# A change to a kernel

A Trainium2 kernel in raw Bass. Each change is traced through the code before it is run; then its result is given, and at the end why.

## The inputs

From the reference program:

~~~python
kernel_name = 'mk_macaron_d4_jaxref_r8_d0d5e8'
~~~

The reference program's inputs, by name, type and shape:

~~~text
L0_attn_src: float32 [16, 256, 128]
L0_attn_Wq: float32 [128, 128]
L0_attn_bq: float32 [128]
L0_attn_Wk: float32 [128, 128]
L0_attn_bk: float32 [128]
L0_attn_Wv: float32 [128, 128]
L0_attn_bv: float32 [128]
L0_attn_Wo: float32 [128, 128]
L0_attn_bo: float32 [128]
L0_ffn_wg: float32 [64, 128]
L0_ffn_shared_w1: float32 [768, 128]
L0_ffn_shared_w2: float32 [128, 384]
L0_ffn_expert_w1: float32 [64, 768, 128]
L0_ffn_expert_w2: float32 [64, 128, 384]
L1_attn_in_W: float32 [128, 128]
L1_attn_in_b: float32 [128]
L1_attn_log_dt: float32 [128]
L1_attn_C: float32 [128, 32, 2]
L1_attn_log_A_real: float32 [128, 32]
L1_attn_A_imag: float32 [128, 32]
L1_attn_D_skip: float32 [128]
L1_attn_glu_W: float32 [256, 128]
L1_attn_glu_b: float32 [256]
L1_attn_out_W: float32 [128, 128]
L1_attn_out_b: float32 [128]
L1_ffn_U1: float32 [128, 32]
L1_ffn_V1: float32 [32, 512]
L1_ffn_b1: float32 [512]
L1_ffn_U2: float32 [512, 32]
L1_ffn_V2: float32 [32, 128]
L1_ffn_b2: float32 [128]
L2_attn_Wq: float32 [128, 128]
L2_attn_Wk: float32 [128, 128]
L2_attn_Wv: float32 [128, 128]
L2_attn_Wo: float32 [128, 128]
L2_attn_global_token_indices: int32 [16]
L2_ffn_W1: float32 [512, 128]
L2_ffn_b1: float32 [512]
L2_ffn_W2: float32 [128, 512]
L2_ffn_b2: float32 [128]
L3_attn_ln_w: float32 [128]
L3_attn_ln_b: float32 [128]
L3_attn_in_proj_w: float32 [512, 128]
L3_attn_conv_w: float32 [256, 1, 4]
L3_attn_conv_b: float32 [256]
L3_attn_x_proj_w: float32 [40, 256]
L3_attn_dt_proj_w: float32 [256, 8]
L3_attn_dt_proj_b: float32 [256]
L3_attn_A_log: float32 [256, 16]
L3_attn_D: float32 [256]
L3_attn_out_proj_w: float32 [128, 256]
L3_ffn_qw: float32 [128, 128]
L3_ffn_qb: float32 [128]
L3_ffn_kw: float32 [128, 32]
L3_ffn_kb: float32 [32]
L3_ffn_vw: float32 [128, 32]
L3_ffn_vb: float32 [32]
L3_ffn_ow: float32 [128, 128]
L3_ffn_ob: float32 [128]
L3_ffn_gate_w: float32 [128, 8]
L3_ffn_w1: float32 [8, 128, 256]
L3_ffn_w2: float32 [8, 256, 128]
L3_ffn_norm1_w: float32 [128]
L3_ffn_norm2_w: float32 [128]
~~~

## The kernel

This version passes the check below. Parts that the changes do not touch are left out, as marked.

~~~python
from contextlib import ExitStack
import concourse.bass as bass
from concourse import mybir
F32 = mybir.dt.float32
BF16 = mybir.dt.bfloat16
U32 = mybir.dt.uint32
I32 = mybir.dt.int32
ALU = mybir.AluOpType
ACT = mybir.ActivationFunctionType
AX_X = mybir.AxisListType.X
P = 128
D = 128
TOKENS = 4096
SEQ = 256
# ... lines 15 to 17 left out
GT = TPG * P
# ... lines 19 to 24 left out
TABLES = 2
FAR = 65536.0
TABLE = TOKENS + DUMPS * SUB
class Phase:
    left = []
    def __init__(self, nc, name):
        self.nc, self.name, self.ctx, self.sems = nc, name, ExitStack(), []
# ... lines 32 to 37 left out
    def sb(self, name, shape, dt=F32):
        return self.ctx.enter_context(self.nc.sbuf_tensor(f"{self.name}_{name}", shape, dt))
    def bank(self, name, dt=F32):
        return self.ctx.enter_context(self.nc.psum_tensor(f"{self.name}_{name}", [P, 512], dt))
    def pair(self, name):
        return self.ctx.enter_context(self.nc.psum_tensor(f"{self.name}_{name}", [P, 1024], F32))
# ... lines 44 to 86 left out
def keep_clock(nc, c, bank, n):
    for _ in range(n):
        nc.tensor.matmul(bank[:, 0:P], c.ident[:, :], c.ident[:, :], start=True, stop=True)
# ... lines 90 to 94 left out
class Rsqrt:
    def __init__(self, ph, c, name, n, y=None):
        self.nc, self.mark = ph.nc, c.mark_g
        self.v, self.t = (ph.sb(f"{name}_{s}", [P, n]) for s in "vt")
        self.y = ph.sb(f"{name}_y", [P, n]) if y is None else y
        self.seeding, self.seeded, self.newton, self.solved = (
            ph.sem(f"{name}_{s}") for s in ("seeding", "seeded", "newton", "solved"))
# ... lines 102 to 137 left out
class Carried:
    def __init__(self, sb):
        self.mv, self.y = sb("carried_mv", [P, TILES, 2]), sb("carried_y", [P, TILES])
        self.roots, self.done = 0, frozenset()
# ... lines 142 to 145 left out
class Following:
    def __init__(self, ph, c, calls, roots):
        self.nc, self.c, self.calls, self.roots = ph.nc, c, calls, roots
        c.carried.roots, c.carried.done = roots, frozenset(t for call in calls for t in call)
        self.st = ph.sb("nx_st", [P, 2, len(calls[0]), 6])
        self.rsqrt = Rsqrt(ph, c, "nx", roots, y=c.carried.y[:, 0:roots])
        self.stats, self.moments = ph.sem("nx_stats"), ph.sem("nx_moments")
# ... lines 153 to 172 left out
class Norms:
    def __init__(self, ph, c, first_tiles):
        roots, done = c.carried.take()
        self.nc, self.x = ph.nc, c.x
        self.ready = roots > 0
        self.head = roots or first_tiles
        self.mv = c.carried.mv if roots else ph.sb("mv", [P, TILES, 2])
        self.y = c.carried.y if roots else ph.sb("ln_y", [P, TILES])
        self.todo = [t for t in range(self.head) if not roots], [t for t in range(self.head, TILES) if t not in done]
        self.rsqrt = [None if roots else Rsqrt(ph, c, "ln0", self.head, y=self.y[:, 0:self.head]),
                      Rsqrt(ph, c, "ln1", TILES - self.head, y=self.y[:, self.head:TILES])]
        self.st = ph.sb("st", [P, TILES, 6])
        self.stats, self.moments = ph.sem("stats"), ph.sem("moments")
# ... lines 186 to 219 left out
class Front:
    def __init__(self, ph, c, x, perm=None, norm=True, late=False):
        nc = ph.nc
        self.nc, self.c, self.x, self.norm, self.late = nc, c, x, norm, late
        self.perm = perm if perm is not None else c.ident
        self.xn = [ph.sb(f"xn{i}", [P, TPG, D]) for i in range(2)]
        self.xnT = [ph.sb(f"xnT{i}", [P, GT]) for i in range(2)]
        self.bank = ph.bank("front")
        self.norms = Norms(ph, c, TPG) if norm else None
        self.rows_ready = ph.sem("rows_ready")
        self.turned = ph.sem("turned")
        self.xnT_ready = ph.sem("xnT_ready")
# ... lines 232 to 338 left out
class Ternary:
    MAGIC = 1.5 * 2.0 ** 23
    MADE = 12
    def __init__(self, nc, ctx):
        self.nc, self.made = nc, False
        self.w1 = ctx.enter_context(nc.sbuf_tensor("ternary_w1", [P, 512], F32))
        self.w2 = ctx.enter_context(nc.sbuf_tensor("ternary_w2", [P, 4, D], F32))
# ... lines 346 to 648 left out
class RoutingApart:
    E, K, CAP = 8, 2, 1280
    DEPTH, LATE = 4, 4
    PER = 16 * TPG * K
    def __init__(self, ph, c, m, source, bank):
        E, K = self.E, self.K
        self.nc, self.c, self.m, self.source, self.bank = ph.nc, c, m, source, bank
        self.wg = ph.sb("wg", [P, E])
        self.row = [ph.sb(f"row{i}", [P, TPG, m.R]) for i in range(self.DEPTH)]
        self.idx = [ph.sb(f"idx{i}", [P, TPG * K], U32) for i in range(self.DEPTH)]
        self.xT = [ph.sb(f"xT{i}", [P, GT]) for i in range(2)]
        self.read = [ph.sb(f"read{i}", [P, 2, TPG, E]) for i in range(2)]
        self.first_slot = ph.sb("first_slot", [P, E])
        self.gates, self.slot, self.over = (ph.sb(n, [P, TPG, E]) for n in ("gates", "slot", "over"))
        self.top, self.topi, self.topf = ph.sb("top", [P, TPG, 8]), ph.sb("topi", [P, TPG, 8], U32), ph.sb("topf", [P, TPG * K])
        self.slotf, self.total = ph.sb("slotf", [P, TPG * K]), ph.sb("total", [P, TPG])
        self.hot, self.pick = [ph.sb(f"hot{i}", [P, TPG * K, E]) for i in range(2)], ph.sb("pick", [P, TPG * K, E])
        self.mask = ph.sb("mask", [P, TPG, E], BF16)
        self.before = [ph.sb(f"before{i}", [P, TPG, E], BF16) for i in range(2)]
        (self.gate_in, self.consts, self.scaled, self.row_ready, self.fronted, self.xT_ready, self.made, self.copied,
         self.e_ready, self.steps, self.masked, self.before_ready, self.weighed, self.idx_ready, self.rows_free) = (
            ph.sem(n) for n in ("gate_in", "rconsts", "src_ready", "row_ready", "fronted", "xT_ready", "lr_made", "lr_copied",
                                "re_ready", "rsteps", "masked", "before_ready", "weighed", "idx_ready", "rows_free"))
        self.sent = [ph.sem(f"sent{i}") for i in range(2)]
        self.count = 0
        self.paced_until = TILES // 2
# ... lines 675 to 681 left out
        return sum(self.group(a, 5) is not None or self.ranked(a) is not None for a in range(b))
# ... lines 683 to 772 left out
    def dve_choose(self, v, n):
# ... lines 774 to 779 left out
        with self.nc.allow_low_precision("zeros and ones, counts up to 32"):
            V.tensor_tensor(self.mask[:, :, :], h4[:, :, 0, :], h4[:, :, 1, :], ALU.add).then_inc(self.masked, 1)
# ... lines 782 to 784 left out
            for t in range(TPG):
                nxt = self.before[u][:, t + 1, :] if t + 1 < TPG else self.before[1 - u][:, 0, :]
                ins = V.tensor_tensor(nxt, self.before[u][:, t, :], self.mask[:, t, :], ALU.add)
# ... lines 788 to 825 left out
    def pe_front(self, pe, n):
        pe.wait_ge(self.scaled, TPG * (n + 1))
        for t in range(TPG):
            ins = self.nc.tensor.transpose(self.bank[:, t * P:(t + 1) * P], self.source[:, TPG * n + t, :], self.c.ident[:, :])
        ins.then_inc(self.fronted, 1)
    def pe_choose(self, pe, lg, rk):
# ... lines 832 to 839 left out
        if rk is not None:
# ... lines 841 to 843 left out
            ins = self.nc.tensor.matmul(self.bank[:, w:2 * w], self.c.below_b[:, :],
                                        self.mask[:, :, :].rearrange("p t e -> p (t e)"), start=False, stop=True)
        ins.then_inc(self.made, 1)
    def pe(self, pe, b):
        if self.group(b, 5) is not None or self.ranked(b) is not None:
            self.pe_choose(pe, self.group(b, 5), self.ranked(b))
        elif self.group(b, 4) is not None:
            self.pe_front(pe, self.group(b, 4))
    def pe_read(self, pe, b):
# ... lines 853 to 856 left out
        elif self.group(b, 4) is not None:
            pe.wait_ge(self.xT_ready, self.group(b, 4) + 1)
    def pe_turned(self, pe, b):
        if self.ranked(b) is not None and self.group(b, 4) is not None:
            pe.wait_ge(self.xT_ready, self.group(b, 4) + 1)
    AFTER = 5
class FullAttention:
    NB, SUBS, LEAD, NX = 16, 8, 14, 7
    DK = 8
    def __init__(self, ph, c, wq, wk, wv, wo, bq=None, bk=None, bv=None, bo=None, addend=None, kept=None):
        def ring(name, n, shape, dt=F32):
            return [ph.sb(f"{name}{i}", shape, dt) for i in range(n)]
        self.nc, self.c, self.ph = ph.nc, c, ph
        self.wq, self.wk, self.wv, self.wo, self.bq, self.bk, self.bv, self.bo = wq, wk, wv, wo, bq, bk, bv, bo
        self.addend, self.kept = addend, kept
        self.LAG, self.NP = (3, 12) if kept is None else (5, 16)
        T = 2 * P
        self.norms = Norms(ph, c, 2)
        self.shift = ph.sb("shift", [P, TILES])
        self.xn, self.xnT = ring("xn", 2, [P, 2, D]), ph.sb("xnT", [P, T])
        self.xb = ring("xb", self.NX, [P, 2, D]) if bo is not None else None
        self.qkT = ring("qkT", 2, [P, 2, T])
        self.qk = ring("qk", 4, [P, 4, 2, T])
        self.va = ring("va", 4, [P, 2, 16, 32])
        self.mx, self.mxT = ring("mx", 3, [P, 2, 16]), ring("mxT", 2, [16, T])
        self.none = ph.sb("none", [16, T])
        self.pT = ring("pT", self.NP, [P, 512])
        self.oU, self.rz = ph.sb("oU", [P, 512]), ph.sb("rz", [P, 16, 2])
        self.on, self.oT = ph.sb("on", [P, T]), ph.sb("oT", [P, T])
        self.junk = ph.sb("junk", [P, 4, T]) if addend is not None else None
        self.sb_ = [ph.bank(f"s{i}") for i in range(3)]
        self.eb = [ph.bank(f"e{i}") for i in range(3)]
        self.acc, self.pb = ph.bank("acc"), ph.bank("misc")
        self.first_made = ph.sem("first_made")
        (self.made, self.shift_ready, self.rows, self.xb_ready, self.turned, self.xnT_ready, self.qk_done,
         self.qkT_ready, self.qk_in, self.v_done, self.v_ready) = (
            ph.sem(s) for s in ("made", "shift_ready", "rows", "xb_ready", "turned", "xnT_ready", "qk_done",
                                "qkT_ready", "qk_in", "v_done", "v_ready"))
        (self.s_done, self.mx_ready, self.mt_done, self.mt_ready, self.mx_in, self.e_done,
         self.p_ready, self.hidden, self.p_late, self.cut_g, self.pv_done, self.acc_read, self.t_done, self.rz_ready, self.on_ready, self.back_done,
         self.oT_ready, self.out_done, self.finished) = (
            ph.sem(s) for s in ("s_done", "mx_ready", "mt_done", "mt_ready", "mx_in", "e_done",
                                "p_ready", "hidden", "p_late", "cut_g", "pv_done", "acc_read", "t_done", "rz_ready", "on_ready", "back_done",
                                "oT_ready", "out_done", "finished"))
    r = None
    def blocks(self):
        return range(-4, self.NB + (self.r.AFTER if self.r else 1))
# ... lines 904 to 907 left out
    def real(self, b):
        return 0 <= b < self.NB
    def inside(self, f):
        return 0 <= f < 16 * self.NB
# ... lines 912 to 915 left out
    def late(self, f):
        return 16 * self.NB - 2 * self.LEAD <= f < 16 * self.NB
    def prob_bank(self, f):
        if not self.late(f):
            return self.eb[f % 3]
        t = f - (16 * self.NB - 2 * self.LEAD)
        return (self.sb_[(16 * self.NB + t) % 3] if t % 6 < 3 else self.eb[f % 3])
# ... lines 923 to 940 left out
    def pool_residual(self, g, n):
# ... lines 942 to 944 left out
        self.nc.gpsimd.tensor_tensor(self.xb[n % self.NX][:, :, :], self.xn[n % 2][:, :, :],
                                     self.bo[:, :].unsqueeze(1).to_broadcast([P, 2, D]), ALU.add
                                     ).then_inc(self.xb_ready, 1)
    HALF_FROM = 229
    def on_vector(self, f):
        return self.kept is not None and (f % 8 == 1 or f >= self.HALF_FROM and f % 2 == 1)
    def by_vector(self, f):
        return (min(f, self.HALF_FROM) + 6) // 8 + max(0, f - self.HALF_FROM + 1) // 2
    def pool_cut(self, g, f):
        if not self.on_vector(f):
            g.wait_ge(self.p_ready, f + 1 - self.by_vector(f))
            t = self.pT[f % self.NP][:, :].bitcast(I32).rearrange("p (h s) -> p h s", h=2)
            self.nc.gpsimd.tensor_tensor(t, t, self.kept[:, f // 8 % 2, :].unsqueeze(1).to_broadcast([P, 2, 2 * P]),
                                         ALU.mult).then_inc(self.cut_g, 1)
    def dve_hide(self, v, f):
# ... lines 960 to 962 left out
        self.nc.vector.tensor_tensor(self.pT[f % self.NP][:, :].rearrange("p (h s) -> p h s", h=2),
                                     self.prob_bank(f)[:, :].rearrange("p (h s) -> p h s", h=2),
                                     self.addend[:, f // 8 % 2, :].unsqueeze(1).to_broadcast([P, 2, 2 * P]),
                                     ALU.add).then_inc(self.hidden, 1)
    def pool(self, g, more=None):
        for b in self.blocks():
# ... lines 969 to 974 left out
            if self.kept is not None and self.real(b):
                for f in range(16 * b, 16 * b + 16):
                    self.pool_cut(g, f)
    def sp(self, sp):
        for b in range(-3, self.NB):
# ... lines 980 to 1014 left out
    def dve_maxima(self, v, f):
# ... lines 1016 to 1021 left out
        if self.addend is None:
# ... lines 1023 to 1025 left out
        else:
            if f >= 2:
                v.wait_ge(self.mx_ready, f - 1)
            for q in range(2):
                m = self.nc.vector.tensor_tensor_reduce(
                    out=self.junk[:, 2 * (f % 2) + q, :], in0=self.score_bank(f)[:, 2 * P * q:2 * P * q + 2 * P],
                    in1=self.addend[:, t, :], scale=1.0, scalar=-3e38, op0=ALU.add, op1=ALU.max,
                    accum_out=self.mx[n % 3][:, t, col + q:col + q + 1])
            m.then_inc(self.mx_ready, 1)
    def dve_values(self, v, n):
# ... lines 1036 to 1042 left out
        for q in range(2):
            o, s = out[:, :, q, :, 8 * q:8 * q + 8], src[:, :, q, :, :]
            if self.bv is None:
                m = self.nc.vector.tensor_copy(o, s)
            else:
                m = self.nc.vector.tensor_tensor(
                    o, s, self.bv[:, :].rearrange("p (a q i d) -> p a q i d", q=2, i=4, d=8)[:, :, q, :, :], ALU.add)
# ... lines 1050 to 1110 left out
    def act_queries_keys(self, a, n):
# ... lines 1112 to 1120 left out
        else:
            nc.scalar.activation(qT, q, ACT.Identity, bias=self.bq[:, 0:1], scale=s).then_inc(self.qkT_ready, 1)
            nc.scalar.activation(kT, k, ACT.Identity, bias=self.bk[:, 0:1]).then_inc(self.qkT_ready, 1)
# ... lines 1124 to 1138 left out
    def act_sums(self, a, n):
# ... lines 1140 to 1142 left out
        self.nc.scalar.activation(self.oU[:, :], self.acc[:, :], ACT.Copy).then_inc(self.acc_read, 1)
# ... lines 1144 to 1148 left out
    def act(self, a, more=None):
        for b, u in self.steps():
# ... lines 1151 to 1163 left out
            if u == (1 if b == -4 else 4) and self.real(b + 4) and self.kept is not None:
# ... lines 1165 to 1168 left out
            if 0 <= late < 16 * self.NB and self.on_vector(late):
# ... lines 1170 to 1174 left out
    def by_quarters(self, columns, lhsT, rhs):
        for j in range(4):
            m = self.nc.tensor.matmul(self.pb[32 * j:32 * j + 32, columns], lhsT[:, 32 * j:32 * j + 32], rhs,
                                      start=True, stop=True, tile_position=(0, 32 * j), skip_group_check=True)
        return m
    def pe_rows(self, pe, n):
# ... lines 1181 to 1185 left out
        for t in range(2):
            m = self.nc.tensor.transpose(self.pb[:, t * P:(t + 1) * P], self.xn[n % 2][:, t, :], self.c.ident[:, :])
        m.then_inc(self.turned, 1)
    def pe_queries_keys(self, pe, n):
        pe.wait_ge(self.xnT_ready, n + 1)
        for x, w in enumerate((self.wq, self.wk)):
            m = self.by_quarters(slice(2 * P * x, 2 * P * x + 2 * P), w[:, :], self.xnT[:, :])
        m.then_inc(self.qk_done, 1)
    def pe_maxima(self, pe, n):
        pe.wait_ge(self.mx_ready, 16 * (n + 1))
        pe.wait_ge(self.qkT_ready, 2 * min(n + 3, self.NB))
        if n + 2 >= self.NB:
            pe.wait_ge(self.finished, n - 2)
        for t in range(2):
            m = self.nc.tensor.transpose(self.pb[0:16, t * P:(t + 1) * P], self.mx[n % 3][:, t, :], self.c.ident[:, :])
        m.then_inc(self.mt_done, 1)
    def pe_turn(self, pe, n):
        pe.wait_ge(self.acc_read, n + 1)
        pe.wait_ge(self.v_ready, min(n + 5, self.NB))
        pe.wait_ge(self.mt_ready, min(n + 3, self.NB))
        if n + 4 >= self.NB and n:
            pe.wait_ge(self.finished, n)
        for t in range(2):
            for r in range(2):
                m = self.nc.tensor.transpose(self.pb[:, (2 * t + r) * P:(2 * t + r + 1) * P],
                                             self.oU[:, (2 * r + t) * P:(2 * r + t + 1) * P], self.c.ident[:, :])
        m.then_inc(self.t_done, 1)
    def pe_values(self, pe, n):
# ... lines 1214 to 1216 left out
        for t in range(2):
            m = self.by_quarters(slice(t * P, (t + 1) * P), self.xnT[:, t * P:(t + 1) * P], self.wv[:, :])
        m.then_inc(self.v_done, 1)
    def pe_back(self, pe, n):
        pe.wait_ge(self.on_ready, n + 1)
        for t in range(2):
            m = self.nc.tensor.transpose(self.pb[:, t * P:(t + 1) * P], self.on[:, t * P:(t + 1) * P],
                                         self.c.ident[:, :])
        m.then_inc(self.back_done, 1)
    def pe_out(self, pe, n):
        pe.wait_ge(self.oT_ready, n + 1)
        for t in range(2):
            m = self.by_quarters(slice(t * P, (t + 1) * P), self.oT[:, t * P:(t + 1) * P], self.wo[:, :])
        m.then_inc(self.out_done, 1)
    def pe_scores(self, pe, f, q):
# ... lines 1232 to 1238 left out
        m = self.nc.tensor.matmul(self.score_bank(f)[:, 2 * P * q:2 * P * q + 2 * P],
                                  self.qk[n % 4][rows, s, 0, t * P:(t + 1) * P], self.qk[n % 4][rows, s, 1, :],
                                  start=True, stop=True, tile_position=(32 * i, 0), skip_group_check=True)
        if q == 1:
            m.then_inc(self.s_done, 1)
    def pe_probs(self, pe, f, q):
# ... lines 1245 to 1248 left out
        t = f - (16 * self.NB - 2 * self.LEAD)
        if q == 0 and 0 <= t < 3:
            pe.wait_ge(self.mx_ready, 16 * self.NB - 2 + t)
        elif q == 0 and f >= 3:
# ... lines 1253 to 1255 left out
            else:
                pe.wait_ge(self.p_ready, at + 1 - (self.by_vector(at) if self.kept is not None else 0))
        elif q == 0 and f == 0:
            pe.wait_ge(self.mx_ready, 2 * self.LEAD)
        rows = slice(32 * i, 32 * i + 32)
        m = self.nc.tensor.matmul(self.prob_bank(f)[:, 2 * P * q:2 * P * q + 2 * P],
                                  self.qk[b % 4][rows, s, 1, kh * P:(kh + 1) * P], self.qk[b % 4][rows, s, 0, :],
                                  start=True, stop=True, tile_position=(32 * i, 0), skip_group_check=True)
        if q == 1:
            m.then_inc(self.e_done, 1)
    def pe_weigh(self, pe, e, q):
        b, v = e // 8, e % 8 // 2
        kh, jj = v // 2, v % 2
        if q == 0:
            if self.kept is None:
# ... lines 1271 to 1278 left out
        for i in (2, 3, 0, 1):
            f = 2 * e + (i - 2 if i >= 2 else i + 2)
            m = self.nc.tensor.matmul(self.acc[32 * i:32 * i + 32, 2 * P * jj:2 * P * jj + 2 * P],
# ... lines 1282 to 1284 left out
                                      tile_position=(0, 32 * i), skip_group_check=True)
# ... lines 1286 to 1306 left out
    def pe(self, pe, weights, others=None):
        for b, u in self.steps():
# ... lines 1309 to 1318 left out
            if self.r and u == 1 and b >= 4:
                pe.wait_ge(self.xnT_ready, min(b + 4, self.NB))
                pe.wait_ge(self.finished, min(b - 1, self.NB))
# ... lines 1322 to 1329 left out
                pe.wait_ge(*others)
            if u == 2 and self.real(b + 3):
                self.pe_queries_keys(pe, b + 3)
            if u == 3 and self.real(b + 1):
                self.pe_maxima(pe, b + 1)
            if u == 4 and self.real(b + 3):
                self.pe_values(pe, b + 3)
            if self.kept is not None and (b, u) == (-3, 4):
                keep_clock(self.nc, self.c, self.acc, 12)
            elif self.kept is not None and b in (-2, -1):
                keep_clock(self.nc, self.c, self.acc, 3)
            if u == 5 and self.real(b - 1):
                self.pe_turn(pe, b - 1)
            if u == 6 and self.real(b - 1):
                self.pe_back(pe, b - 1)
            if u == 7 and self.real(b - 1):
                self.pe_out(pe, b - 1)
W_KZ = 383
class StateKernel:
    N, M = 32, 32
# ... lines 1350 to 1354 left out
    def __init__(self, ph, w, kz):
        self.nc, self.w, self.kz = ph.nc, w, kz
        N, M = self.N, self.M
        self.ldt, self.cc, self.lar, self.ai, self.dsk = (ph.sb(n, s) for n, s in (
            ("ldt", [P, 1]), ("cc", [P, 2, N]), ("lar", [P, N]), ("ai", [P, N]), ("dsk", [P, 1])))
        self.mi, self.mf = ph.sb("mi", [P, M], I32), ph.sb("mf", [P, M])
        self.dt, self.ar = ph.sb("dt", [P, 1]), ph.sb("ar", [P, N])
        self.dr, self.di = ph.sb("dr", [P, N]), ph.sb("di", [P, N])
        self.argr, self.argi, self.turns, self.mag, self.sn, self.cs = (
            ph.sb(n, [P, N, M]) for n in ("argr", "argi", "turns", "mag", "sn", "cs"))
        self.nr, self.ni, self.tr, self.ti, self.den, self.t0, self.cr, self.ci = (
            ph.sb(n, [P, N]) for n in ("nr", "ni", "tr", "ti", "den", "t0", "cr", "ci"))
        self.pr, self.pi, self.pt = (ph.sb(n, [P, N, 16]) for n in ("pr", "pi", "pt"))
        self.big, self.big2 = ph.sb("big", [P, N, 256]), ph.sb("big2", [P, 4, 256])
        self.kk = ph.sb("kk", [P, W_KZ])
        self.loaded, self.placed, self.step, self.to_act, self.from_act, self.stored = (
            ph.sem(f"kz_{s}") for s in ("loaded", "placed", "step", "to_act", "from_act", "stored"))
# ... lines 1372 to 1496 left out
class Routing:
    E, K, CAP, F = 64, 8, 160, 3
    DEPTH = 8
# ... lines 1500 to 1502 left out
    def __init__(self, ph, c, m, front, logits, hidden, out, kept=GROUPS):
        E = self.E
        self.nc, self.c, self.m = ph.nc, c, m
        self.hidden, self.out = hidden, out
        self.front, self.rank, self.logits = front[:, :], front[:, 0:TPG * E], logits[:, 0:TPG * E]
        self.wg, self.w1, self.w2 = c.gate, ph.sb("sw1", [P, 768]), ph.sb("sw2", [P, self.F, D])
        self.row = [ph.sb(f"row{i}", [P, TPG, m.R]) for i in range(self.DEPTH)]
        self.idx = [ph.sb(f"idx{i}", [P, TPG, self.K], U32) for i in range(self.DEPTH)]
        self.full = [ph.sb(f"full{i}", [P, 1], I32) for i in range(self.DEPTH)]
        self.least = ph.sb("leastf", [P, 1])
        self.base = ph.sb("base", [P, E])
        self.lg, self.gates, self.left, self.valid, self.key = (
            ph.sb(n, [P, TPG, E]) for n in ("lg", "gates", "left", "valid", "key"))
        self.top, self.last = ph.sb("top", [P, TPG, 8]), ph.sb("last", [P, TPG, 8])
        self.mx, self.total = ph.sb("rmx", [P, TPG]), ph.sb("total", [P, TPG])
        self.mask = ph.sb("mask", [P, TPG, E], BF16)
        self.before = [ph.sb(f"before{i}", [P, TPG, E], BF16) for i in range(2)]
        self.xT = [ph.sb(f"xT{i}", [P, GT]) for i in range(kept)]
        self.sT = [ph.sb(f"sT{i}", [P, GT]) for i in range(2)]
        self.gT = [ph.sb(f"gT{i}", [P, self.F, GT]) for i in range(2)]
        self.st, self.mv = ph.sb("rst", [P, 2, 6]), ph.sb("rmv", [P, TILES, 2])
        self.rsqrt = Rsqrt(ph, c, "rln", TPG)
        (self.shared_in, self.consts, self.stats, self.moments, self.rows_ready, self.fronted, self.xT_ready,
         self.l_done, self.l_ready, self.e_ready, self.steps, self.masked, self.before_ready, self.ranked, self.rank_read, self.idx_ready,
         self.least_ready, self.full_ready) = (
            ph.sem(s) for s in ("shared_in", "rconsts", "rstats", "rmoments", "rows_ready", "fronted", "xT_ready",
                                "l_done", "l_ready", "re_ready", "rsteps", "masked", "before_ready", "ranked", "rank_read", "idx_ready",
                                "least_ready", "full_ready"))
        self.h_done, self.silu_ready, self.gated, self.so_done, self.added = (
            ph.sem(s) for s in ("h_done", "silu_ready", "gated", "so_done", "added"))
        self.rows_free, self.sent = ph.sem("rows_free"), ph.sem("sent")
        self.early = [ph.sem(f"early{i}") for i in range(2)]
        self.count = 0
# ... lines 1536 to 1607 left out
    def dve_choose(self, v, n):
# ... lines 1609 to 1615 left out
        V.tensor_scalar(self.mask[:, :, :], self.left[:, :, :], 0.0, None, ALU.is_lt).then_inc(self.masked, 1)
# ... lines 1617 to 1733 left out
class BlockAttention:
    NB, DK, B = 16, 16, 64
    QK_IN, MX_IN, RING = 80, 16, 5
    def __init__(self, ph, c, wq, wk, wv, wo, bq, bk, bv, bo):
        def ring(name, n, shape):
            return [ph.sb(f"{name}{i}", shape) for i in range(n)]
        self.nc, self.c = ph.nc, c
        self.wq, self.wk, self.wv, self.wo, self.bq, self.bk, self.bv, self.bo = wq, wk, wv, wo, bq, bk, bv, bo
        T = 2 * P
        self.norms = Norms(ph, c, 2)
        self.xn, self.xnT = ring("xn", 2, [P, 2, D]), ph.sb("xnT", [P, T])
        self.qkT = ring("qkT", 2, [P, 2, T])
        self.qk = ring("qk", self.RING, [P, 2, 2, T])
        self.va = ring("va", self.RING, [P, 2, 8, 32])
        self.mx, self.mxT = ring("mx", 2, [P, 2, 8]), ring("mxT", 2, [8, T])
        self.none = ph.sb("none", [8, T])
        self.pT = ring("pT", 2, [P, 4, T])
        self.oU, self.rz = ph.sb("oU", [P, 2, 2, P]), ph.sb("rz", [P, 16])
        self.on, self.oT = ph.sb("on", [P, T]), ph.sb("oT", [P, T])
        self.strip = [ph.bank(f"strip{i}") for i in range(4)]
        self.acc = [ph.bank(f"acc{i}") for i in range(2)]
        self.fb, self.pb = ph.bank("front"), ph.bank("back")
        (self.made, self.rows, self.xb_ready, self.turned, self.xnT_ready, self.qk_done,
         self.qkT_ready, self.v_done, self.v_ready) = (
            ph.sem(s) for s in ("made", "rows", "xb_ready", "turned", "xnT_ready", "qk_done",
                                "qkT_ready", "v_done", "v_ready"))
        self.first_made = ph.sem("first_made")
        self.qk_in = [ph.sem(f"qk_in{i}") for i in range(2)]
        self.mx_in = [ph.sem(f"mx_in{i}") for i in range(2)]
        (self.s_done, self.mx_ready, self.mt_done, self.mt_ready, self.e_done, self.p_ready, self.pv_done,
         self.acc_read, self.t_done, self.rz_ready, self.on_ready, self.back_done, self.oT_ready, self.out_done,
         self.finished) = (
            ph.sem(s) for s in ("s_done", "mx_ready", "mt_done", "mt_ready", "e_done", "p_ready", "pv_done",
                                "acc_read", "t_done", "rz_ready", "on_ready", "back_done", "oT_ready", "out_done",
                                "finished"))
# ... lines 1769 to 1915 left out
    def act_queries_keys(self, a, n):
# ... lines 1917 to 1919 left out
        for x, (bias, s) in enumerate(((self.bq, self.DK ** -0.5), (self.bk, 1.0))):
# ... lines 1921 to 1928 left out
    def act_probs(self, a, n):
# ... lines 1930 to 1932 left out
        for i in range(4):
            self.nc.scalar.activation(self.pT[n % 2][:, i, :], self.strip[i][:, 0:2 * P], ACT.Exp
                                      ).then_inc(self.p_ready, 1)
    def act_sums(self, a, n):
# ... lines 1937 to 1939 left out
        for k in range(2):
            self.nc.scalar.activation(
                self.oU[:, :, :, self.B * k:self.B * k + self.B].rearrange("p t s q -> p (t s) q"),
                self.acc[k][:, 0:2 * P].rearrange("p (a q) -> p a q", q=self.B), ACT.Copy).then_inc(self.acc_read, 1)
# ... lines 1944 to 1971 left out
    def by_quarters(self, out, lhsT, rhs):
        for j in range(4):
            m = self.nc.tensor.matmul(out[32 * j:32 * j + 32, :], lhsT[:, 32 * j:32 * j + 32], rhs,
                                      start=True, stop=True, tile_position=(0, 32 * j), skip_group_check=True)
        return m
    def pe_rows(self, pe, n):
# ... lines 1978 to 1980 left out
        for t in range(2):
            m = self.nc.tensor.transpose(self.fb[:, t * P:(t + 1) * P], self.xn[n % 2][:, t, :], self.c.ident[:, :])
        m.then_inc(self.turned, 1)
    def pe_strips(self, n, which):
        B = self.B
        for a in range(4):
            t, s = a // 2, a % 2
            for i in range(4):
                qk = self.qk[n % self.RING][32 * i:32 * i + 32, s, :, :]
                for k in range(2):
                    tok = slice(t * P + k * B, t * P + k * B + B)
                    m = self.nc.tensor.matmul(self.strip[i][B * k:B * k + B, a * B:a * B + B], qk[:, which, tok],
                                              qk[:, 1 - which, tok], start=True, stop=True,
                                              tile_position=(32 * i, B * k), skip_group_check=True)
        return m
    def pe_scores(self, pe, n):
# ... lines 1997 to 1999 left out
        elif n:
            pe.wait_ge(self.mx_ready, 4 * n)
        self.pe_strips(n, 0).then_inc(self.s_done, 1)
    def pe_probs(self, pe, n):
        pe.wait_ge(self.mx_in[n % 2], self.MX_IN * (n // 2 + 1))
        pe.wait_ge(self.mx_ready, 4 * min(n + 3, self.NB))
        if n + 2 >= self.NB:
            pe.wait_ge(self.p_ready, 4 * n)
        self.pe_strips(n, 1).then_inc(self.e_done, 1)
    def pe_queries_keys(self, pe, n):
        pe.wait_ge(self.xnT_ready, n + 1)
        for x, w in enumerate((self.wq, self.wk)):
            m = self.by_quarters(self.fb[:, 2 * P * x:2 * P * x + 2 * P], w[:, :], self.xnT[:, :])
        m.then_inc(self.qk_done, 1)
    def pe_values(self, pe, n):
        pe.wait_ge(self.qkT_ready, 2 * (n + 1))
        for t in range(2):
            m = self.by_quarters(self.fb[:, t * P:(t + 1) * P], self.xnT[:, t * P:(t + 1) * P], self.wv[:, :])
        m.then_inc(self.v_done, 1)
    def pe_turn(self, pe, n):
        pe.wait_ge(self.acc_read, 2 * (n + 1))
        pe.wait_ge(self.mt_ready, min(n + 3, self.NB))
        if n:
            pe.wait_ge(self.finished, n)
        for t in range(2):
            for s in range(2):
                m = self.nc.tensor.transpose(self.pb[:, (2 * t + s) * P:(2 * t + s + 1) * P], self.oU[:, t, s, :],
                                             self.c.ident[:, :])
        m.then_inc(self.t_done, 1)
    def pe_maxima(self, pe, n):
# ... lines 2030 to 2032 left out
        elif n:
            pe.wait_ge(self.mt_ready, n)
        for t in range(2):
            m = self.nc.tensor.transpose(self.pb[0:8, t * P:(t + 1) * P], self.mx[n % 2][:, t, :],
                                         self.c.ident[:, :])
        m.then_inc(self.mt_done, 1)
    def pe_back(self, pe, n):
        pe.wait_ge(self.on_ready, n + 1)
        for t in range(2):
            m = self.nc.tensor.transpose(self.pb[:, t * P:(t + 1) * P], self.on[:, t * P:(t + 1) * P],
                                         self.c.ident[:, :])
        m.then_inc(self.back_done, 1)
    def pe_weigh(self, pe, n):
        B = self.B
# ... lines 2047 to 2056 left out
        for t in range(2):
            for s in range(2):
                for i in range(4):
                    for k in range(2):
                        rows, at = slice(B * k, B * k + B), (2 * t + s) * B
                        m = self.nc.tensor.matmul(
                            self.acc[k][32 * i:32 * i + 32, at:at + B],
                            self.va[n % self.RING][rows, t, 4 * s + i, :], self.pT[n % 2][rows, i, at:at + B],
                            start=True, stop=True, tile_position=(B * k, 32 * i), skip_group_check=True)
        m.then_inc(self.pv_done, 1)
    def pe_out(self, pe, n):
        pe.wait_ge(self.oT_ready, n + 1)
        pe.wait_ge(self.mt_ready, min(n + 4, self.NB))
        for t in range(2):
            m = self.by_quarters(self.pb[:, t * P:(t + 1) * P], self.oT[:, t * P:(t + 1) * P], self.wo[:, :])
        m.then_inc(self.out_done, 1)
    def pe(self, pe, weights, others):
        r = self.r
        for b in self.steps():
            if b == -4:
                pe.wait_ge(*weights)
            if self.real(b + 2):
                self.pe_scores(pe, b + 2)
            if self.real(b + 4):
                self.pe_queries_keys(pe, b + 4)
            if b == -4:
                pe.wait_ge(*others)
            if self.real(b - 1):
                self.pe_turn(pe, b - 1)
            if self.group(b, 6) is not None:
                r.pe_rank(pe, self.group(b, 6))
            if self.group(b, 4) is not None:
                r.pe_logits(pe, self.group(b, 4))
            if self.real(b):
                self.pe_probs(pe, b)
            if self.real(b + 4):
                self.pe_values(pe, b + 4)
            if self.group(b, 3) is not None:
                r.pe_front(pe, self.group(b, 3))
            if self.real(b - 1):
                self.pe_back(pe, b - 1)
            if self.real(b + 5):
                self.pe_rows(pe, b + 5)
            if self.real(b + 2):
                self.pe_maxima(pe, b + 2)
            if self.real(b):
                self.pe_weigh(pe, b)
            if self.real(b - 1):
                self.pe_out(pe, b - 1)
            if self.shared(b) is not None:
                if self.shared(b) == 0:
                    pe.wait_ge(self.p_ready, 4 * self.NB)
                    pe.wait_ge(self.v_ready, self.NB)
                    pe.wait_ge(self.finished, self.NB)
                r.pe_shared(pe, self.shared(b))
        r.pe_out(pe, GROUPS - 1)
def block_attention(nc, c, name, w, m, mats):
    with Phase(nc, name) as ph:
        wq, wk, wv, wo = (ph.sb(s, [P, D]) for s in ("wq", "wk", "wv", "wo"))
        bq, bqs, bk = ph.sb("bq", [P, 1]), ph.sb("bqs", [P, 1]), ph.sb("bk", [P, 1])
        bv, bo = ph.sb("bv", [P, 2, D]), ph.sb("bo", [P, D])
        at = BlockAttention(ph, c, wq, wk, wv, wo, bqs, bk, bv[:, :, :].rearrange("p t d -> p (t d)"), bo)
        at.r = Routing(ph, c, m, *at.acc, (at.strip[0:2], at.strip[2:4]), (at.fb, at.pb))
# ... lines 2120 to 2123 left out
        def _(sp):
            for dst, src in ((bq, "bq"), (bk, "bk"), (wq, "Wq"), (wk, "Wk")):
                sp.dma_start(dst[:], w["L0_attn_" + src]).then_inc(weights, 16)
            for dst, src in ((wv, "Wv"), (wo, "Wo")):
                sp.dma_start(dst[:], w["L0_attn_" + src]).then_inc(others, 16)
            for t in range(2):
                sp.dma_start(bv[:, t, :], w["L0_attn_bv"][0, :].partition_broadcast(P)).then_inc(others, 16)
            sp.dma_start(bo[:, :], w["L0_attn_bo"][0, :].partition_broadcast(P)).then_inc(others, 16)
# ... lines 2132 to 2135 left out
        def _(g):
            g.wait_ge(at.rows, 2)
            g.wait_ge(weights, 64)
            nc.gpsimd.tensor_scalar(bqs[:, :], bq[:, :], at.DK ** -0.5, None, ALU.mult).then_inc(ready, 1)
# ... lines 2140 to 2154 left out
class WindowMask:
    HALF, NG = 32, 16
    STEPS = 5 + NG + 2 * 7
    def __init__(self, nc, ctx):
        self.nc, self.made = nc, False
        self.addend = ctx.enter_context(nc.sbuf_tensor("addend", [P, 2, SEQ], F32))
        self.kept = ctx.enter_context(nc.sbuf_tensor("kept", [P, 2, SEQ], I32))
    def within(self, ph):
# ... lines 2163 to 2165 left out
        self.cpos, self.hit_q = self.addend[:, 1, :], ph.sb("hit_q", [P, 2])
        self.cposi, self.hit_k = self.kept[:, 0, :], self.kept[:, 1, :].bitcast(F32)
# ... lines 2168 to 2175 left out
    def dve(self, v):
# ... lines 2177 to 2192 left out
        for t in range(2):
            link(nc.vector.tensor_scalar(gneg[:, :], gf[:, :], pos[:, t:t + 1], None, ALU.is_equal))
            link(nc.vector.tensor_reduce(hit_q[:, t:t + 1], gneg[:, :], AX_X, ALU.max))
            d = self.addend[:, t, :]
# ... lines 2197 to 2200 left out
            link(nc.vector.tensor_copy(self.kept[:, t, :], d))
            nc.vector.tensor_scalar(d, d, -1.0, 1e30, ALU.add, ALU.mult).then_inc(self.finished, 1)
        v.wait_ge(self.finished, 2)
def window_attention(nc, c, name, w):
    with Phase(nc, name) as ph:
        wq, wk, wv, wo = (ph.sb(s, [P, D]) for s in ("wq", "wk", "wv", "wo"))
        mask = c.mask
        fresh = not mask.made
        if fresh:
            mask.within(ph)
        at = FullAttention(ph, c, wq, wk, wv, wo, addend=mask.addend, kept=mask.kept)
        weights = ph.sem("weights")
        nx = Following(ph, c, [(2 * n, 2 * n + 1) for n in range(at.NB - 1)], HEAD)
        block = ph.block()
        @block.sync
        def _(sp):
            for dst, src in ((wq, "Wq"), (wk, "Wk"), (wv, "Wv"), (wo, "Wo")):
                sp.dma_start(dst[:], w["L2_attn_" + src]).then_inc(weights, 16)
            if fresh:
                mask.sp(sp, w)
            at.sp(sp)
        @block.gpsimd
        def _(g):
            if fresh:
                mask.pool()
            at.norms.pool(g, 0)
            at.pool_setup(g)
            at.pool(g, lambda b: g.wait_ge(mask.steps, mask.STEPS) if b == -1 and fresh else None)
            nx.pool(g)
        @block.vector
        def _(v):
# ... lines 2232 to 2234 left out
            def more(b, u):
                if fresh and (b, u) == (-3, 2):
                    mask.dve(v)
# ... lines 2238 to 2240 left out
                if (b, u) == (at.NB - 2, 4):
# ... lines 2242 to 2250 left out
class Mixture:
    def __init__(self, nc, ctx, name, E):
        self.apart = E == 8
        self.E, self.R = E, D + (2 * E if self.apart else E + 1)
        self.rows = nc.dram_tensor(f"{name}_rows", (SLOTS, self.R), F32, kind="Internal").ap()
        if self.apart:
            self.all_tables = nc.dram_tensor(f"{name}_tables", (TABLES * TABLE, D), F32, kind="Internal").ap()
            self.tables = [self.all_tables[i * TABLE:(i + 1) * TABLE, :] for i in range(TABLES)]
        else:
            self.tables = [nc.dram_tensor(f"{name}_table{i}", (TABLE, D), F32, kind="Internal").ap()
                           for i in range(TABLES)]
        self.rows_cleared, self.tables_cleared = (
            ctx.enter_context(nc.semaphore(f"{name}_{n}_cleared")) for n in ("rows", "tables"))
# ... lines 2264 to 2284 left out
def routing_alone(nc, c, name, w, m, mats, kernel):
    with Phase(nc, name) as ph:
        front, logits = ph.bank("front"), ph.bank("logits")
        hidden = [[ph.bank(f"h{i}{j}") for j in range(2)] for i in range(2)]
        r = Routing(ph, c, m, front, logits, hidden, [ph.bank(f"o{i}") for i in range(2)], kept=3)
# ... lines 2290 to 2367 left out
class Matrices:
    def __init__(self, ph, w1, w2, C1, KC, places):
        self.w1, self.w2, self.places = w1, w2, places
        self.t1 = [ph.sb(f"w1_{i}", [P, C1 * P]) for i in range(places)]
        self.t2 = [ph.sb(f"w2_{i}", [P, KC, D]) for i in range(places)]
        self.loaded = [ph.sem(f"loaded{i}") for i in range(places)]
# ... lines 2374 to 2386 left out
        S = A * sub
# ... lines 2388 to 2536 left out
def combine(nc, c, name, tables):
    with Phase(nc, name) as ph:
        DEPTH = 4
        acc = [ph.sb(f"acc{i}", [P, TABLES, GT]) for i in range(DEPTH)]
# ... lines 2541 to 2546 left out
        def _(sp):
            def load(i, u):
# ... lines 2549 to 2551 left out
                for t in range(TABLES):
                    sp.dma_start(acc[u][:, t, :].rearrange("p (t d) -> p t d", t=TPG),
# ... lines 2554 to 2564 left out
        def _(v):
            def sums(i, u, k):
# ... lines 2567 to 2569 left out
                nc.vector.tensor_tensor(s01[u % 2][:, :], acc[u][:, 0, :], acc[u][:, 1, :], ALU.add).then_inc(free, 1)
# ... lines 2571 to 2593 left out
        both = [ph.sb(f"both{k}", [P, TPG, 2, D]) for k in range(GROUPS)]
# ... lines 2595 to 2686 left out
        with Phase(nc, name + "m") as outer:
            mats = Matrices(outer, w["L3_ffn_w1"], w["L3_ffn_w2"], 2, 2, 8)
            grouped_attention(nc, c, name + "a", w, src, m, mats)
            experts(nc, c, name + "e", w, m, mats, 8, 2, 2, 2, False, sub=P, U=10, unroll=20)
        combine_normed(nc, c, name + "c", m, src, "L3_ffn_norm2_w", w, out)
def grouped_attention(nc, c, name, w, src, m, mats):
    with Phase(nc, name) as ph:
        wq, wk, wv, wo = (ph.sb(s, [P, D]) for s in ("wq", "wk", "wv", "wo"))
        bq, bqs, bk = ph.sb("bq", [P, 1]), ph.sb("bqs", [P, 1]), ph.sb("bk", [P, 1])
        bv, bo, nw = ph.sb("bv", [P, 2, D]), ph.sb("bo", [P, D]), ph.sb("nw", [P, D])
        at = FullAttention(ph, c, wq, wk, wv, wo, bq=bqs, bk=bk, bv=bv[:, :, :].rearrange("p t d -> p (t d)"), bo=bo)
        sg = [ph.sb(f"sg{i}", [P, 2, D]) for i in range(2)]
        sq, ss = ph.sb("sq", [P, 2, D]), ph.sb("ss", [P, 2])
        rms = [Rsqrt(ph, c, n, 2) for n in ("rms", "rms_late")]
        LATE = at.NB - 2
        at.r = RoutingApart(ph, c, m, src, at.pb)
        weights, others, ready, squared = (ph.sem(n) for n in ("weights", "others", "ready", "squared"))
        OTHERS = 96
        block = ph.block(drained=False)
        def of(n):
            return (rms[0], n) if n < LATE else (rms[1], n - LATE)
        @block.sync
        def _(sp):
            for dst, s in ((bq, "qb"), (bk, "kb"), (wq, "qw"), (wk, "kw")):
                sp.dma_start(dst[:], w["L3_ffn_" + s]).then_inc(weights, 16)
            for dst, s in ((wv, "vw"), (wo, "ow")):
                sp.dma_start(dst[:], w["L3_ffn_" + s]).then_inc(others, 16)
            sp.dma_start(bo[:, :], w["L3_ffn_ob"][0, :].partition_broadcast(P)).then_inc(others, 16)
            for t in range(2):
                sp.dma_start(bv[:, t, :], w["L3_ffn_vb"][0, :].partition_broadcast(P)).then_inc(others, 16)
# ... lines 2717 to 2734 left out
        def _(v):
            def scale_bias():
                v.wait_ge(weights, 64)
                nc.vector.tensor_scalar(bqs[:, :], bq[:, :], at.DK ** -0.5, None, ALU.mult).then_inc(ready, 1)
# ... lines 2739 to 2785 left out
class Convolution:
    CH, RING = 8, 12
    CHUNKS = D // CH
    def __init__(self, ph, kz):
        self.nc, self.kz = ph.nc, kz
        self.top = [ph.sb(f"top{i}", [P, self.CH, SEQ]) for i in range(self.RING)]
        self.loaded = [ph.sem(f"loaded{i}") for i in range(self.CHUNKS)]
# ... lines 2793 to 2828 left out
        for _ in sk.steps(v):
            pass
def s4d_input(nc, c, name, w, cv):
    with Phase(nc, name) as ph:
        win, bin_, bo = ph.sb("win", [P, D]), ph.sb("bin", [P, D]), ph.sb("bo", [P, D])
# ... lines 2834 to 2839 left out
        def _(sp):
            sp.dma_start(win[:, :], w["L1_attn_in_W"]).then_inc(weights, 16)
            for dst, src in ((bin_, "in_b"), (bo, "out_b")):
                sp.dma_start(dst[:, :], w["L1_attn_" + src][0, :].partition_broadcast(P)).then_inc(weights, 16)
        @block.gpsimd
        def _(g):
# ... lines 2846 to 2848 left out
            for k in range(GROUPS):
                g.wait_ge(fr.rows_ready, TPG * (k + 1))
                xt = tiles4(c.x, k)
                nc.gpsimd.tensor_tensor(xt, xt, bo[:, :].unsqueeze(1).to_broadcast([P, TPG, D]), ALU.add
# ... lines 2853 to 2898 left out
def s4d_mix(nc, c, name, w, cv):
    with Phase(nc, name) as ph:
        wg, wo, bg = ph.sb("wg", [P, 2 * D]), ph.sb("wo", [P, D]), ph.sb("bg", [P, 2])
        yb = [ph.bank(f"y{i}") for i in range(2)]
        DEPTH = 4
# ... lines 2904 to 2909 left out
        mask = c.mask if c.mask and not c.mask.made else None
# ... lines 2911 to 3019 left out
def mamba(nc, c, name, w):
    c.carried.take()
    with Phase(nc, name + "m") as ph:
        CC, N, RK = 2, 16, 8
# ... lines 3024 to 3030 left out
        win, xpw, dtw, wo = ph.sb("win", [P, 512]), ph.sb("xpw", [P, CC, P]), ph.sb("dtw", [RK, 256]), ph.sb(
# ... lines 3032 to 3533 left out
def program(nc, w, out, which=range(11)):
    Phase.left = []
    with ExitStack() as ctx:
        c = Consts()
        def sb(name, shape, dt=F32):
            return ctx.enter_context(nc.sbuf_tensor(name, shape, dt))
        c.x = sb("x_state", [P, TILES, D])
        c.ident, c.mirror, c.ones = (sb(n, [P, P]) for n in ("ident", "mirror", "ones"))
        c.mark_v, c.mark_g, c.mark_a, c.mark_p = (
            ctx.enter_context(nc.semaphore(f"mark_{n}")) for n in ("vector", "gpsimd", "scalar", "tensor"))
# ... lines 3544 to 3554 left out
        c.mask = WindowMask(nc, ctx) if 6 in which else None
# ... lines 3556 to 3634 left out
~~~

## The check

Each version is built for the chip and then run in the instruction-level simulator with its race detector on. The run must end, and the outputs must be finite and agree with the reference within bounds. A version can fail by a data race, a semaphore race, a deadlock, NaN or inf, wrong values, a read of memory that it has not written, or a refusal by the build. The simulator fills memory that was never written with NaN and refuses most reads of bytes that still belong to an earlier tile.

## Change 1, to the kernel above

~~~diff
--- before.py
+++ after.py
@@ -2070,11 +2070,17 @@
         for t in range(2):
             m = self.by_quarters(self.pb[:, t * P:(t + 1) * P], self.oT[:, t * P:(t + 1) * P], self.wo[:, :])
         m.then_inc(self.out_done, 1)
+    def keep_clock(self, b, n):
+        if b < 0 or 9 <= b <= self.NB:
+            for _ in range(n):
+                self.nc.tensor.matmul(self.strip[3][:, 2 * P:3 * P], self.c.ident[:, :], self.c.ident[:, :],
+                                      start=True, stop=True, skip_group_check=True)
     def pe(self, pe, weights, others):
         r = self.r
         for b in self.steps():
             if b == -4:
                 pe.wait_ge(*weights)
+            self.keep_clock(b, 6)
             if self.real(b + 2):
                 self.pe_scores(pe, b + 2)
             if self.real(b + 4):
@@ -2087,12 +2093,14 @@
                 r.pe_rank(pe, self.group(b, 6))
             if self.group(b, 4) is not None:
                 r.pe_logits(pe, self.group(b, 4))
+            self.keep_clock(b, 4)
             if self.real(b):
                 self.pe_probs(pe, b)
             if self.real(b + 4):
                 self.pe_values(pe, b + 4)
             if self.group(b, 3) is not None:
                 r.pe_front(pe, self.group(b, 3))
+            self.keep_clock(b, 4)
             if self.real(b - 1):
                 self.pe_back(pe, b - 1)
             if self.real(b + 5):
@@ -2101,6 +2109,7 @@
                 self.pe_maxima(pe, b + 2)
             if self.real(b):
                 self.pe_weigh(pe, b)
+            self.keep_clock(b, 4)
             if self.real(b - 1):
                 self.pe_out(pe, b - 1)
             if self.shared(b) is not None:
~~~

### Trace

1. The diff, in order.
   - Hunk 1 adds `keep_clock(b, n)`. For `b < 0` or `9 <= b <= 16` it issues n matmuls of `c.ident` by `c.ident` into `strip[3][:, 256:384]`. It has no wait and no increment.
   - Hunk 1 also calls it with 6 at the top of a step, after the weights wait at b = -4 and before `pe_scores`.
   - Hunk 2 calls it with 4 before `pe_probs`, and with 4 after `pe_values` and `pe_front`, ahead of `pe_back`.
   - Hunk 3 calls it with 4 after `pe_weigh` and before `pe_out`.

2. Legality. `ident` is `[P, P]` F32, so each output is 128 partitions by 128 fp32, 512 bytes at byte 1024 of a 2 KiB bank. That fits one bank and is a PSUM target. No new allocation is made.

3. Are values disturbed? Scores and probabilities are written by `pe_strips` at columns `a * B:a * B + B`, 0 to 255. The new columns are 256 to 383, so no data byte is shared. `start=True` clears the written bits of the whole bank, but every strip matmul is itself `start=True, stop=True`, so no partial sum is lost. This closes for values.

4. Is `ident` written in time? `pe_rows` transposes with the same `c.ident`. The code that makes it and any wait on it is left out, so this stays open but is not the deciding place.

5. Who else touches bank `strip[3]`? ScalarE reads it in `act_probs`: `self.strip[i][:, 0:2 * P]` with `p_ready` incremented four times per block. The maxima also come from the strips, signalled by `mx_ready` four times per block; their body is left out. The Trainium skill's PSUM page states that a TensorE write and a ScalarE or VectorE access to one bank and quadrant at once is a collision, even at disjoint columns. So step 3 does not settle ordering.

6. Top call, b = 9. In step 8 `pe_probs(8)` filled the strips, and `pe_weigh(8)` needs `pT` made from them. Its waits are in lines 2047 to 2056, left out, but it consumes `pT[n % 2]` for all i, so the reads of `strip[3]` should be behind it. The call after `pe_weigh(9)` has the same position. Both look ordered.

7. Second call, b = -2. `pe_scores(0)` ends in `s_done`. Then `pe_queries_keys(2)` waits only `xnT_ready` 3, and `pe_turn` is not real. Four matmuls into `strip[3]` follow. The next printed wait for maxima, `mx_ready, 4 * min(n + 3, self.NB)`, sits in `pe_probs`, first run at b = 0. `pe_values(2)` waits `qkT_ready` 6, which concerns queries and keys, not block 0's maxima.

8. Second call, b = 9. `pe_scores(11)` is issued, then `pe_queries_keys(13)` and `pe_turn(8)`. The latter waits `acc_read` 18, `mt_ready` 11 and `finished` 8; `mt_ready` 11 covers maxima 0 to 10, not 11. `pe_probs(9)` waits `mx_ready` 48 for block 11, and that wait comes after the new matmuls. Routing waits in `pe_rank` and `pe_logits` are unseen, though they concern other banks.

9. Third call, b = 9. `pe_probs(9)` writes all four strips and increments `e_done`. ScalarE then reads strips 0, 1, 2, 3 in turn, giving `p_ready` 37 to 40. TensorE goes on to `pe_values(13)`, whose wait is `qkT_ready` 28, concerning block 13's queries and keys. No printed wait in this stretch asks `p_ready` 40. The four new matmuls can therefore write `strip[3]` while the fourth exponential reads it.

10. Last trips. At b = 15, `pe_values(19)` is not real, so not even the `qkT_ready` wait stands between `pe_probs(15)` and the third call; `pe_front`'s waits, if it runs, are unseen. ScalarE owes four activations of 256 columns, while the PE needs only to reach its next instruction. At b = 16, scores and probabilities are no longer real, and `pe_shared` starts only after `p_ready` 64, so that trip is milder.

11. Hang? The additions carry no semaphore and each sits on the PE queue without a wait, so no count or cycle changes.

12. Weighing. Values and liveness hold. The faults are the second call against the maxima reads, met first near b = -2, and the third call against `act_probs` from b = 9. Neither has a printed wait closing it. The residual doubt is whether an unseen wait orders them, or whether disjoint columns escape the detector. The forecast is an unordered PSUM bank conflict on `strip[3]`.

Verdict before the run: it fails with a data race (chance of passing: 22 in 100).

### Result

The version failed with a data race.

~~~text
PsumBankConflict: PSUM bank conflict (core 0): DVE READ(l0a_strip3) and the earlier PE WRITE(l0a_strip3) both use PSUM bank 3, partitions 0-31, and nothing orders them: the earlier instruction is PE instruction #1261 and engine DVE is only synchronized with PE instructions through #1250.
Prior Instruction I-5307 :  PE Matmult out=[dt.float32@l0a_strip3_set+256:[[512, 128], [1, 128]]] in=[dt.float32@ident_set:[[128, 128], [1, 128]], dt.float32@ident_set:[[128, 128], [1, 128]]] start_tensor_calc=True stop_tensor_calc=True tile_size=(128, 128) tile_position=(0, 0) 
Current Instruction I-3535 : DVE TensorReduce out=[dt.float32@l0a_mx0_set+6:[[16, 128], [8, 2], [1, 2]]] in=[dt.float32@l0a_strip3_set:[[512, 128], [64, 4], [1, 64]]] op=AluOpType.max axis=AxisListType.X  update:S[l0a_mx_ready]++1
~~~

## Trying a fix

Step 7 found this fault. `l0a_strip3` columns 256 to 383 are the second call's output. DVE's `TensorReduce` into `l0a_mx0` is block 0's maxima read, and DVE is synchronized with PE only through #1250, while the unordered matmul is #1261. Step 9's third call has the same slip with ScalarE; both need a bank with no reader in flight.

~~~diff
--- before.py
+++ after.py
@@ -2039,4 +2039,5 @@
     def pe_back(self, pe, n):
         pe.wait_ge(self.on_ready, n + 1)
+        self.keep_clock(n + 1, 4, self.pb)
         for t in range(2):
             m = self.nc.tensor.transpose(self.pb[:, t * P:(t + 1) * P], self.on[:, t * P:(t + 1) * P],
@@ -2071,8 +2072,8 @@
             m = self.by_quarters(self.pb[:, t * P:(t + 1) * P], self.oT[:, t * P:(t + 1) * P], self.wo[:, :])
         m.then_inc(self.out_done, 1)
-    def keep_clock(self, b, n):
+    def keep_clock(self, b, n, bank):
         if b < 0 or 9 <= b <= self.NB:
             for _ in range(n):
-                self.nc.tensor.matmul(self.strip[3][:, 2 * P:3 * P], self.c.ident[:, :], self.c.ident[:, :],
+                self.nc.tensor.matmul(bank[:, 2 * P:3 * P], self.c.ident[:, :], self.c.ident[:, :],
                                       start=True, stop=True, skip_group_check=True)
     def pe(self, pe, weights, others):
@@ -2081,5 +2082,5 @@
             if b == -4:
                 pe.wait_ge(*weights)
-            self.keep_clock(b, 6)
+            self.keep_clock(b, 6, self.strip[3])
             if self.real(b + 2):
                 self.pe_scores(pe, b + 2)
@@ -2090,9 +2091,9 @@
             if self.real(b - 1):
                 self.pe_turn(pe, b - 1)
+            self.keep_clock(b, 4, self.acc[1])
             if self.group(b, 6) is not None:
                 r.pe_rank(pe, self.group(b, 6))
             if self.group(b, 4) is not None:
                 r.pe_logits(pe, self.group(b, 4))
-            self.keep_clock(b, 4)
             if self.real(b):
                 self.pe_probs(pe, b)
@@ -2101,5 +2102,6 @@
             if self.group(b, 3) is not None:
                 r.pe_front(pe, self.group(b, 3))
-            self.keep_clock(b, 4)
+            if b < 0:
+                self.keep_clock(b, 4, self.acc[1])
             if self.real(b - 1):
                 self.pe_back(pe, b - 1)
@@ -2110,5 +2112,5 @@
             if self.real(b):
                 self.pe_weigh(pe, b)
-            self.keep_clock(b, 4)
+            self.keep_clock(b, 4, self.strip[3])
             if self.real(b - 1):
                 self.pe_out(pe, b - 1)
~~~

After `pe_turn` waits `acc_read`, `acc[1]` is free until `pe_logits`; before b = 0 attention leaves it unused. After `on_ready`, `pb` is as free as the transposes of `pe_back` need. The two calls left on `strip[3]` follow the maxima and probability waits. No count or space changes. The remaining risk is a left-out reader of `acc[1]`, or a left-out wait in `pe_weigh` or `pe_maxima` that is weaker than its operands suggest. A pass is likely. Chance of passing: 84 in 100.

The patched version passed the check.

The run confirms that the moved matmuls pass the check; no chip ran the patched version. It cures the fault by moving them to banks already free, with no wait added. From b = 9 the third call follows the `on_ready` wait, so it no longer fills that wait and stands ahead of `pe_back`'s transposes. The calls kept on `strip[3]` rest on left-out waits of `pe_maxima` and `pe_weigh`. The moved calls rest on left-out lines too: those that raise `on_ready` after the reads of `pb`, and those that order the routing's reads of `acc[1]`. No run tested the `pb` move alone.

## Why change 1 failed

The deciding rule is that two engines on one PSUM bank and quadrant need an order, even at disjoint columns; the message and the Trainium skill's PSUM page agree. Before the change, the next strip writers waited first, by `4 * n` in `pe_scores` or `4 * min(n + 3, self.NB)` in `pe_probs`. A chip would be harmed if the accesses overlap: that page measures `PSUM_COLLISION`, with wrong data in the reads.

The trace in hindsight. Step 7 decided it, with the rule from step 5. One part of step 7 is false: "The next printed wait for maxima" is not the one in `pe_probs` "first run at b = 0"; `pe_scores(1)` at b = -1 comes earlier, and its printed `elif n` wait asks `mx_ready` 4, unless the left-out `if` above it takes n = 1. It still comes after the blamed matmuls. Step 7 also left out that the third call at b = -2 has the same gap. The result settles that disjoint columns do not escape the detector. The race against `act_probs` (steps 9 and 10) was not reported; in the patched version that call writes `pb` inside `pe_back` from b = 9, and `acc[1]` before b = 0. Step 6 rested on the left-out waits of `pe_weigh`, and step 4 on unprinted lines; the pass of the patched version, which keeps both calls of step 6 on `strip[3]`, agrees with them.

To carry over. When clock-keeping matmuls are added into unused columns of a live PSUM bank, check that every other engine's read or write of that bank and quadrant is ordered before or after them, because disjoint columns give no protection.
